# A change to a kernel

A Trainium2 kernel in raw Bass. Each change is traced through the code before it is run; then its result is given, and at the end why.

## The inputs

From the reference program:

~~~python
kernel_name = 'mk_xattn_ffn_d4_seqx_r4_f92e62'
~~~

The reference program's inputs, by name, type and shape:

~~~text
x: float32 [4, 1024, 256]
ctx_1024: float32 [4, 77, 256]
mask_1x1xSxS2_ik0: int32 [1, 1, 1024, 77]
L0_xattn_Wq: float32 [256, 256]
L0_xattn_bq: float32 [256]
L0_xattn_Wk: float32 [256, 256]
L0_xattn_bk: float32 [256]
L0_xattn_Wv: float32 [256, 256]
L0_xattn_bv: float32 [256]
L0_xattn_Wo: float32 [256, 256]
L0_xattn_bo: float32 [256]
L0_ffn_signatures_raw: float32 [64, 256]
L0_ffn_knot_values: float32 [8]
L0_ffn_temperature: float32 [1]
L0_ffn_compress_w1: float32 [256, 64]
L0_ffn_compress_b1: float32 [64]
L0_ffn_compress_w2: float32 [64, 2]
L0_ffn_compress_b2: float32 [2]
L0_ffn_spline_w1: float32 [64, 2, 16]
L0_ffn_spline_b1: float32 [64, 16]
L0_ffn_spline_w2: float32 [64, 16, 1]
L0_ffn_spline_b2: float32 [64, 1]
L0_ffn_directions: float32 [64, 256]
L0_ffn_norm_gamma: float32 [256]
L0_ffn_norm_beta: float32 [256]
L0_ffn_output_scale: float32 [1]
L1_xattn_Wq: float32 [256, 256]
L1_xattn_bq: float32 [256]
L1_xattn_Wk: float32 [256, 16]
L1_xattn_bk: float32 [16]
L1_xattn_Wv: float32 [256, 16]
L1_xattn_bv: float32 [16]
L1_xattn_Wo: float32 [256, 256]
L1_xattn_bo: float32 [256]
L1_ffn_router: float32 [256, 8]
L1_ffn_experts_gate: float32 [8, 256, 128]
L1_ffn_experts_up: float32 [8, 256, 128]
L1_ffn_experts_down: float32 [8, 128, 256]
L1_ffn_shared_gate: float32 [256, 256]
L1_ffn_shared_up: float32 [256, 256]
L1_ffn_shared_down: float32 [256, 256]
L2_xattn_w1_w: float32 [256, 256]
L2_xattn_w1_b: float32 [256]
L2_xattn_w2_w: float32 [256, 512]
L2_xattn_w2_b: float32 [256]
L2_ffn_group_centroids: float32 [8, 256]
L2_ffn_expert_centroids: float32 [32, 256]
L2_ffn_bias: float32 [32]
L2_ffn_wg: float32 [32, 256, 512]
L2_ffn_wu: float32 [32, 256, 512]
L2_ffn_wd: float32 [32, 512, 256]
L2_ffn_sg: float32 [256, 512]
L2_ffn_su: float32 [256, 512]
L2_ffn_sd: float32 [512, 256]
L3_xattn_w_out: float32 [256, 256]
L3_xattn_b_out: float32 [256]
L3_ffn_w1: float32 [1024, 256]
L3_ffn_conv_w: float32 [1024, 1, 3]
L3_ffn_conv_b: float32 [1024]
L3_ffn_w2: float32 [256, 1024]
~~~

## The kernel

This version passes the check below. Parts that the changes do not touch are left out, as marked.

~~~python
import concourse.bass as bass
from concourse import mybir
from contextlib import ExitStack
import numpy as np
f32 = mybir.dt.float32
bf16 = mybir.dt.bfloat16
i32 = mybir.dt.int32
u32 = mybir.dt.uint32
f32r = mybir.dt.float32r
ALU = mybir.AluOpType
ACT = mybir.ActivationFunctionType
AX = mybir.AxisListType.X
P = 128
B, S, D = 4, 1024, 256
KC = D // P
CTX, CTXP = 77, 80
H, DH = 16, 16
HH = H // 2
BLK = HH * CTXP // P
G = 2
TT = 4
TOK = TT * P
GT = G * TT
NT, NCL, TPC = 64, 8, 8
CH, GRID, KNOTS = 64, 16, 8
E1, DE = 8, 128
E2, G2, K2, HE = 32, 8, 4, 512
CAP = int(B * S / E2 * K2 * 1.25)
# ... lines 29 to 37 left out
NH = B * G
# ... lines 39 to 48 left out
class Sems:
    def __init__(self, nc, ctx):
        self.nc, self.ctx, self.all = nc, ctx, []
    def one(self, name):
        s = self.ctx.enter_context(self.nc.semaphore(name))
# ... lines 54 to 69 left out
def build(nc, a, out):
    top = ExitStack()
    with top:
        x1 = nc.dram_tensor("x_after_l2", (B, S, D), f32, kind="Internal").ap()
        buf = nc.dram_tensor("expert_in", (E2 * CAP, D), f32, kind="Internal").ap()
        oute = nc.dram_tensor("expert_out", (E2 * CAP, D), f32, kind="Internal").ap()
        slots = nc.dram_tensor("slots", (B * G, P, TT * K2), u32, kind="Internal").ap()
        gates = nc.dram_tensor("gates", (B * G, P, TT * K2), f32, kind="Internal").ap()
        def sbt(name, shape, dt=f32, ctx=top):
            return ctx.enter_context(nc.sbuf_tensor(name, shape, dt))
        GP = [top.enter_context(nc.psum_tensor(f"GP{g}", [P, 1024], f32)) for g in range(G)]
        SC = [top.enter_context(nc.psum_tensor(f"SC{g}", [P, 1024], f32)) for g in range(G)]
        ident = sbt("ident", [P, P])
        identb = sbt("identb", [P, P], bf16)
        onesf = sbt("onesf", [P, P])
        headof = sbt("headof", [P, HH])
        blockhead = sbt("blockhead", [P, BLK, HH])
        eps = sbt("eps", [P, 1])
        common = dict(nc=nc, a=a, sbt=sbt, GP=GP, SC=SC, ident=ident, identb=identb, onesf=onesf,
                      headof=headof, blockhead=blockhead, eps=eps, x1=x1, buf=buf, oute=oute,
                      slots=slots, gates=gates, out=out)
        scattered = [top.enter_context(nc.semaphore(f"scattered{g}")) for g in range(G)]
# ... lines 92 to 101 stand in the diff
    return ap.rearrange("p (j n) -> p j n", j=2)[:, :, 0:4 * CTXP].rearrange("p j (h k) -> p j h k", k=CTXP)[:, :, :, 0:CTX]
def heads(pr):
# ... lines 104 to 136 left out
def attention_pe(nc, pe, T, sm, n, queries, qwait, Kbd, Vbd, SC, GP, ident, identb, mask, between=None):
# ... lines 138 to 169 left out
def attention_dve(nc, dve, T, sm, n, link, SC, between=None):
    for slot in range(UNITS + 1):
        for g in range(G):
            u = slot
            if u < UNITS:
# ... lines 175 to 180 left out
                nc.vector.tensor_tensor(pr, src, bc_last(mx, CTX), ALU.subtract).then_inc(sm["shifted"][g], 1)
# ... lines 182 to 190 left out
def attention_act(nc, act, T, sm, n, GP, scale, between=None):
# ... lines 192 to 211 left out
def attention_pool(nc, pool, T, sm, n, between=None):
# ... lines 213 to 218 left out
        if between is not None:
            between(v)
# ... lines 221 to 226 stand in the diff
    w = {}
    w["raw"] = sb("raw", [P, sum(k * n for _, k, n in SPLIT_WEIGHTS)])
    at = 0
    for name, k, n in SPLIT_WEIGHTS:
        w[name] = w["raw"][:, at:at + k * n].rearrange("p (k n) -> p k n", k=k)
        at += k * n
# ... lines 233 to 236 left out
    w["before"] = sb("before", [P, P], bf16)
    w["onesb"] = sb("onesb", [P, P], bf16)
    return w
NXA = 5
# ... lines 241 to 247 left out
def attention_units():
    units, at, after = [], {}, {}
    for h in range(NH + 2):
        for layer, half in ((0, h), (1, h - 2)):
            if 0 <= half < NH:
                for u in range(UNITS):
                    at[(h + 1) * PERIOD + (EARLY if layer and half >= NH - 2 else layer * UNITS) + u] = len(units)
                    units.append((layer, half, u))
# ... lines 256 to 262 stand in the diff
            return sbt(name, shape, dt, ctx)
        def two(name, shape, dt=f32):
            return [sb(f"{name}_{g}", shape, dt) for g in range(G)]
        X = [sb(f"X{i}", [P, TT, D]) for i in range(NXA)]
        XN, XP = two("XN", [P, TT, D]), sb("XP", [P, TT, D])
        XT = sb("XT", [P, KC, TOK])
        QT, OT = two("QT", [P, KC, TOK]), two("OT", [P, KC, TOK])
# ... lines 270 to 274 left out
        router1, route2, iota32, count, ctxT, before, onesb = (W[n] for n in ("router1", "route2", "iota32", "count", "ctxT", "before", "onesb"))
# ... lines 276 to 306 left out
        HG = sb("HG", [P, TOK])
# ... lines 308 to 319 left out
        with pre:
# ... lines 321 to 323 left out
            raw, sgs, hi = (XN[0][0:NT, i, :] for i in range(3))
# ... lines 325 to 353 left out
            def _(sp):
# ... lines 355 to 365 left out
            def _(pool):
# ... lines 367 to 386 left out
            def _(dve):
# ... lines 388 to 409 left out
                nc.vector.tensor_tensor(sgs[:, :], raw[:, :], hi[:, :], ALU.add).then_inc(quant, 1)
# ... lines 411 to 424 left out
            def _(act):
# ... lines 426 to 430 left out
            def _(pe):
# ... lines 432 to 443 left out
        with rnd:
# ... lines 445 to 462 left out
            x_in, x_out = ([sm_all.one(f"t_{n}{i}") for i in range(NXA)] for n in ("x_in", "x_out"))
            xmidv = xmid.rearrange("b (g t p) d -> (b g) p t d", g=G, p=P)
# ... lines 465 to 469 left out
            with nc.Block() as block:
                @block.sync
                def _(sp):
                    def load(h):
                        if h >= NXA:
                            sp.wait_ge(x_out[h % NXA], 16 * (h // NXA))
                        sp.dma_start(X[h % NXA][:, :, :], xv[h]).then_inc(x_in[h % NXA], 16)
                    def context(b):
                        sp.wait_ge(k_psum, b)
                        sp.wait_ge(crep_ready, b)
# ... lines 480 to 486 stand in the diff
                        sp.dma_start(dst, src).then_inc(late_in, 16)
                    for e in range(NZERO):
                        sp.dma_start(buf[e * P * ZR * ZREP:(e + 1) * P * ZR * ZREP, :].rearrange("(p z r) n -> p z (r n)", p=P, r=ZR),
                                     bc_at(zeros[:, :], 1, ZREP))\
                            .then_inc(zero_in, 16)
                    for h in range(-1, NH + 3):
                        if h >= 0 and h % G == 0 and h // G + 1 < B:
                            context(h // G + 1)
                        if h >= 3:
                            store(h - 3)
# ... lines 497 to 503 stand in the diff
                    def normalise(n):
# ... lines 505 to 507 left out
                    def add_row(h, row, ready, done):
                        pool.wait_ge(ready, h + 1)
                        x = X[h % NXA][:, :, :]
                        nc.gpsimd.tensor_tensor(x, x, bc_at(row[:, :], 1, TT), add).then_inc(done, 1)
                    def add_spline(h):
# ... lines 513 to 515 left out
                        nc.gpsimd.tensor_tensor(x, x, XN[h % G][:, :, :], add).then_inc(x2_ready, 1)
# ... lines 517 to 564 left out
                def _(act):
                    def root(h, var, mv, sd, done):
                        act.wait_ge(var, h + 1)
                        nc.scalar.activation(sd[:, :], mv[:, :, 1], ACT.Sqrt, bias=eps[:, :]).then_inc(done, 1)
# ... lines 569 to 573 left out
                    def take_xt(h, ready, done):
                        act.wait_ge(ready, h + 1)
                        nc.scalar.activation(flat(XT), mid[:, :], ACT.Copy).then_inc(done, 1)
# ... lines 577 to 585 left out
                    def take_ot(n):
# ... lines 587 to 590 left out
                        nc.scalar.activation(OT[layer][:, u // TT, u % TT * P:(u % TT + 1) * P], unit_output(ptrans), ACT.Copy).then_inc(ot_ready, 1)
# ... lines 592 to 613 left out
                    def take_hidden(h):
                        act.wait_ge(hid_psum, h + 1)
                        nc.scalar.activation(HG[0:CH, :], wide[0:CH, TOK:2 * TOK], ACT.Gelu, bias=cb1c[:, :]).then_inc(hid_ready, 1)
# ... lines 617 to 676 left out
                def _(pe):
# ... lines 678 to 836 left out
                def _(dve):
# ... lines 838 to 947 left out
                    for h in range(-1, NH + 3):
                        p, c1, c2, c3, c = h + 1, h - 1, h - 2, h - 3, context_of(h)
                        for s in range(PERIOD):
# ... lines 951 to 969 left out
                            if s == 6 and p < NH:
                                if p >= G:
                                    dve.wait_ge(x_in[p % NXA], 16 * len(range(p % NXA + (NXA if p % NXA < G else 0), p + 1, NXA)))
# ... lines 973 to 1013 left out
NX = 4
NRING = 3
# ... lines 1016 to 1019 left out
def ff_steps():
    steps, gate_up, down, pending = [], {}, {}, []
    for h in range(NH + 2):
        for s in range(slots_of(h)):
# ... lines 1024 to 1026 left out
            elif s in range(5, 9) and h <= NH:
                step = ("C", h - 2, s - 5) if 0 <= h - 2 else None
# ... lines 1029 to 1034 left out
                if len(pending) > LAG_DOWN:
                    down[h, s] = pending.pop(0)
# ... lines 1037 to 1044 stand in the diff
CLOSES = [not (kind == "C" and e < FFN2 - 1 or kind == "A" and e == E1) for kind, h, e in STEPS]
TAKES = [sum(CLOSES[:q + 1]) for q in range(len(STEPS))]
# ... lines 1047 to 1050 left out
def step_of(kind, h, e):
    return STEPS.index((kind, h, e))
def ln_no(h, which):
    i = h // G
    return {1: max(1, 3 * i), 2: 3 * i + 2, 3: 3 * i + 4 - (i == LAST_I)}[which]
def split_no(h, which):
    i = h // G
    return max(1, 2 * i) if which == 1 else 2 * i + 3 - (i == LAST_I)
def ring_no(h, which):
    if which == 1:
        return h if h < 2 else 2 * h - 2
    return 2 * h + 3 if h < NH - 2 else 2 * h + 2 - (h - (NH - 2))
def ring_user(n):
    for h in range(NH):
# ... lines 1065 to 1071 stand in the diff
            return sbt("ff_" + name, shape, dt, ctx)
        def two(name, shape, dt=f32):
# ... lines 1074 to 1084 stand in the diff
        high, low = ({n: sb(f"{n}_{part}", [P, k, c], f32r) for n, k, c in SPLIT_WEIGHTS} for part in ("hi", "lo"))
        WS = (high, low)
        XTs = [[sb(f"XT{part}_{i}", [P, KC, TOK], f32r) for part in ("hi", "lo")] for i in range(NRING)]
        Hs = [[sb(f"H{part}_{i}", [P, TOK], f32r) for part in ("hi", "lo")] for i in range(2)]
        HF = two("HF", [P, TOK])
        X = two("X", [P, TT, D]) + T["X"]
        ctxN = sb("ctxN", [CTXP, D])
        w1_2, w2_2, router1, route2, b1_2c, b2_2r, bias2r, iota32, count, ctxT, before, onesb = (
            W[n] for n in ("w1_2", "w2_2", "router1", "route2", "b1_2c", "b2_2r", "bias2r", "iota32", "count", "ctxT", "before", "onesb"))
        m1 = two("m1", [P, TT])
        coef = two("coef", [P, TT, E1])
        prob = two("prob", [P, TT, E1])
        top8, idx8, idxf = two("top8", [P, TT, 8]), two("idx8", [P, TT, 8], u32), two("idxf", [P, TT, 8])
        ssq = two("ssq", [P, TT])
# ... lines 1099 to 1105 stand in the diff
        slot_in, slot_out = two("slot_in", [P, TT, K2], u32), two("slot_out", [P, TT, K2], u32)
        far, place = two("far", [P, TT, K2]), two("place", [P, TT, K2])
        xmidv, x1v = (v.rearrange("b (g t p) d -> (b g) p t d", g=G, p=P) for v in (xmid, x1))
        ctxTv = a["ctx_T"].rearrange("b (k p) n -> b p k n", p=P)
        rnd = ExitStack()
        with rnd:
            sm_all = Sems(nc, rnd)
            sm = {n: sm_all.pair("f_" + n) for n in (
                "var_ready", "sd_ready", "rstd_ready", "xn_ready", "xt_psum", "xt_ready", "xt_high", "xt_low", "q_psum", "q_ready",
# ... lines 1115 to 1117 left out
            split_high, vector_low, pool_low = (sm_all.one("f_" + n) for n in ("split_high", "vector_low", "pool_low"))
            gu_psum, silu_ready, h_mult, h_high, h_low, dn_psum, dn_taken, vchain, achain, ctx_in = (
                sm_all.one("f_" + n) for n in ("gu_psum", "silu_ready", "h_mult", "h_high", "h_low", "dn_psum", "dn_taken", "vchain", "achain", "ctx_in"))
            x_in, x_out = ([sm_all.one(f"f_{n}{i}") for i in range(NX)] for n in ("x_in", "x_out"))
            def nth(h):
                return h // G + 1
            with nc.Block() as block:
                @block.sync
                def _(sp):
                    for h in range(NX):
                        if h == G:
                            sp.wait_ge(vector_low, len(VECTOR_LOW))
                            sp.wait_ge(pool_low, len(POOL_LOW))
                        sp.dma_start(X[h][:, :, :], xmidv[h]).then_inc(x_in[h], 16)
# ... lines 1132 to 1134 left out
                    for h in range(NH + 2):
                        if h >= 3 and h - 3 < NH:
                            c = h - 3
                            sp.wait_ge(dn_taken, TAKES[step_of("C", c, FFN2 - 1)])
# ... lines 1139 to 1144 stand in the diff
                            g = c % G
                            sp.wait_ge(sm["slots_ready"][g], nth(c))
                            sp.dma_start(slots[c], slot_out[g][:, :, :].rearrange("p t k -> p (t k)")).then_inc(sm["stored"][g], 16)
                            sp.dma_start(gates[c], gk[g][:, :, :].rearrange("p t k -> p (t k)")).then_inc(sm["stored"][g], 16)
# ... lines 1149 to 1153 left out
                    sp.wait_ge(dn_taken, TAKES[step_of("C", c, FFN2 - 1)])
                    sp.dma_start(x1v[c], X[c % NX][:, :, :]).then_inc(x_out[c % NX], 16)
                    for i in range(NX):
                        sp.wait_ge(x_out[i], 16 * (NH // NX))
# ... lines 1158 to 1160 left out
                def _(pool):
                    def low_hidden(q):
                        hi, lo = Hs[q % 2]
                        pool.wait_ge(h_high, q + 1)
                        nc.gpsimd.tensor_tensor(lo[:, :], HF[q % 2][:, :], hi[:, :].bitcast(f32), ALU.subtract).then_inc(h_low, 1)
                    def add_bias(h):
                        g = h % G
                        pool.wait_ge(sm["xn_ready"][g], ln_no(h, 2))
                        x = X[h % NX][:, :, :]
                        nc.gpsimd.tensor_tensor(x, x, bc_at(b2_2r[:, :], 1, TT), ALU.add).then_inc(sm["x_bias"][g], 1)
                    def scatter(h, t, half):
# ... lines 1172 to 1174 left out
                        for k in range(half * (K2 // 2), (half + 1) * (K2 // 2)):
                            nc.gpsimd.indirect_dma_start(
# ... lines 1177 to 1189 stand in the diff
                            if s in range(0, 4) and 3 <= h <= NH + 1:
                                scatter(h - 3, s // 2 + 2, s % 2)
# ... lines 1192 to 1195 left out
                    for g in range(G):
                        pool.wait_ge(scattered[g], B * (16 * TT * K2))
                @block.scalar
                def _(act):
                    link = Chain(act, achain)
                    def root(h, which):
                        g = h % G
                        act.wait_ge(sm["var_ready"][g], ln_no(h, which))
                        nc.scalar.activation(T["sd"][g][:, :], T["mv"][g][:, :, 1], ACT.Sqrt, bias=eps[:, :]).then_inc(sm["sd_ready"][g], 1)
                    def apply(h, which):
                        g = h % G
                        act.wait_ge(sm["rstd_ready"][g], ln_no(h, which))
# ... lines 1208 to 1211 left out
                        if which == 2 and h + 1 < NH:
                            act.wait_ge(sm["xt_psum"][1 - g], ln_no(h + 1, 1))
                        if which == 3 and h >= 2:
                            act.wait_ge(scattered[g], (h // G) * (16 * TT * K2))
                        dst = T["XS"][g] if which == 3 else XN
                        for t in range(TT):
                            last = nc.scalar.activation(dst[:, t, :], X[h % NX][:, t, :], ACT.Identity, bias=T["nm"][g][:, t:t + 1],
                                                        scale=T["rstd"][g][:, t:t + 1])
                        last.then_inc(sm["xn_ready"][g], 1)
# ... lines 1221 to 1228 stand in the diff
                        nc.scalar.activation(T["XT"][g][:, :, :].rearrange("p k n -> p (k n)"), GP[1][:, :], ACT.Copy).then_inc(sm["xt_ready"][g], 1)
                    def high_xt(h, which):
                        g, n = h % G, ring_no(h, which)
                        act.wait_ge(sm["xt_ready"][g], ln_no(h, which))
                        if n >= NRING:
                            act.wait_ge(gu_psum, ring_user(n - NRING) + 1)
                        nc.scalar.activation(XTs[n % NRING][0][:, :, :], T["XT"][g][:, :, :], ACT.Copy).then_inc(sm["xt_high"][g], 1)
# ... lines 1236 to 1246 left out
                    def take_pt(h):
                        g = h % G
                        act.wait_ge(sm["pt_psum"][g], nth(h))
                        nc.scalar.activation(T["PT"][g][:, :], GP[1][0:CTXP, 0:TOK], ACT.Copy).then_inc(sm["pt_ready"][g], 1)
                    def take_ot(h):
                        g = h % G
                        act.wait_ge(sm["ot_psum"][g], nth(h))
                        nc.scalar.activation(OT[:, :, :].rearrange("p k n -> p (k n)"), GP[1][:, :], ACT.Copy).then_inc(sm["ot_ready"][g], 1)
# ... lines 1255 to 1269 left out
                        nc.scalar.activation(gk[g][:, :, :], gk[g][:, :, :], ACT.Exp).then_inc(sm["g_exp"][g], 1)
                    def silu(q):
                        act.wait_ge(gu_psum, q + 1)
                        if q >= 2:
                            act.wait_ge(h_mult, q - 1)
                        if q == 0:
                            act.wait_ge(vector_low, VECTOR_LOW.index("wsd2") + 1)
                        nc.scalar.activation(HG[q % 2][:, :], SC[q % 2][:, 0:TOK], ACT.Silu).then_inc(silu_ready, 1)
                    def hidden_high(q):
                        act.wait_ge(h_mult, q + 1)
                        if q >= 2:
                            act.wait_ge(dn_psum, q - 1)
                        nc.scalar.activation(Hs[q % 2][0][:, :], HF[q % 2][:, :], ACT.Copy).then_inc(h_high, 1)
                    def split(names):
# ... lines 1284 to 1298 stand in the diff
                            if q is not None:
                                silu(q)
# ... lines 1301 to 1337 left out
                def _(pe):
                    def gate_up(q):
                        kind, h, e = STEPS[q]
                        which = 1 if kind == "A" else 3
                        x = XTs[ring_no(h, which) % NRING]
                        if e == 0:
                            pe.wait_ge(sm["xt_low"][h % G], split_no(h, which))
                        if q >= 2:
                            pe.wait_ge(h_mult, q - 1)
# ... lines 1347 to 1354 stand in the diff
                        elif e < E1:
                            gate, up, at = "wg1", "wu1", e
                        else:
                            gate, up, at = "wsg1", "wsu1", e - E1
                        for o, n in ((0, gate), (TOK, up)):
                            for k in range(KC):
                                last = three_products(nc, SC[q % 2][:, o:o + TOK], [w[n][:, k, at * P:(at + 1) * P] for w in WS],
                                                      [v[:, k, :] for v in x], k == 0, k == KC - 1)
                        last.then_inc(gu_psum, 1)
                    def down(q):
                        kind, h, e = STEPS[q]
                        name = "wd1" if kind == "A" else "wsd2"
                        pe.wait_ge(h_low, q + 1)
                        if q == 0:
                            pe.wait_ge(pool_low, POOL_LOW.index("wd1") + 1)
# ... lines 1370 to 1375 left out
                    def transpose_xn(h, which):
                        g = h % G
                        pe.wait_ge(sm["xn_ready"][g], ln_no(h, which))
# ... lines 1379 to 1383 left out
                    def router(h):
                        g = h % G
                        pe.wait_ge(sm["xt_ready"][g], ln_no(h, 1))
                        for t in range(TT):
                            for k in range(KC):
                                last = nc.tensor.matmul(GP[1][:, t * E1:(t + 1) * E1], T["XT"][g][:, k, t * P:(t + 1) * P], router1[:, k, :],
                                                        start=k == 0, stop=k == KC - 1)
                        last.then_inc(sm["r1_psum"][g], 1)
# ... lines 1392 to 1396 left out
                                last = nc.tensor.matmul(GP[1][:, c * TOK:(c + 1) * TOK], w1_2[:, k, c * P:(c + 1) * P], T["XT"][g][:, k, :],
                                                        start=k == 0, stop=k == KC - 1)
# ... lines 1399 to 1438 left out
                                last = nc.tensor.matmul(GP[1][:, t * n:(t + 1) * n], T["XT"][g][:, k, t * P:(t + 1) * P], route2[:, k, :],
                                                        start=k == 0, stop=k == KC - 1)
                        last.then_inc(sm["r2_psum"][g], 1)
                    def places(h):
# ... lines 1443 to 1448 left out
                                nc.tensor.matmul(o, onesb[:, :], Mh[g][:, i, :], start=False, stop=i == t - 1)
                        for t in range(TT):
# ... lines 1451 to 1463 stand in the diff
                                pe.wait_ge(sm["y_taken"][c % G], nth(c))
                                transpose_xn(c, 3)
                            if s == 2 and c >= 0:
                                route(c)
                            if s == 4 and 0 <= b < NH:
                                if c >= 0:
                                    pe.wait_ge(sm["r2_taken"][c % G], nth(c))
                                elif h < NH:
                                    pe.wait_ge(sm["r1_taken"][h % G], nth(h))
# ... lines 1473 to 1484 left out
                                project_out(b, (2, 3))
# ... lines 1486 to 1491 stand in the diff
                            if (h, s) in DOWN:
# ... lines 1493 to 1502 left out
                def _(dve):
                    link = Chain(dve, vchain)
                    tt, tsc, stt = nc.vector.tensor_tensor, nc.vector.tensor_scalar, nc.vector.scalar_tensor_tensor
                    def ln_stats(h, which):
                        g, x = h % G, X[h % NX]
                        if which == 1:
                            dve.wait_ge(x_in[h % NX], 16 * (h // NX + 1))
# ... lines 1510 to 1528 left out
                    def hidden(q):
                        dve.wait_ge(silu_ready, q + 1)
# ... lines 1531 to 1536 stand in the diff
                        dve.wait_ge(dn_psum, q + 1)
                        if kind == "A" and e < E1:
# ... lines 1539 to 1545 left out
                    def router_shift(h):
                        g = h % G
                        dve.wait_ge(sm["r1_psum"][g], nth(h))
                        nc.vector.tensor_copy(prob[g][:, :, :], GP[1][:, 0:TT * E1].rearrange("p (t e) -> p t e", e=E1)).then_inc(sm["r1_taken"][g], 1)
                        dve.wait_ge(sm["r1_taken"][g], nth(h))
                        link(nc.vector.reduce_max(m1[g][:, :], prob[g][:, :, :], AX))
                        tt(prob[g][:, :, :], prob[g][:, :, :], bc_last(m1[g][:, :], E1), ALU.subtract).then_inc(sm["sub_ready"][g], 1)
# ... lines 1553 to 1570 left out
                    def softmax_shift(h):
# ... lines 1572 to 1575 left out
                        tt(T["PR0"][g][:, 0:TT, 0:CTX], src, bc_last(T["mx"][g][:, 0:TT], CTX), ALU.subtract).then_inc(sm["shifted"][g], 1)
# ... lines 1577 to 1632 left out
                    def route_picks(h):
# ... lines 1634 to 1641 left out
                        tt(gk[g][:, :, :], top8[g][:, :, 0:K2], bc_last(top8[g][:, :, 0], K2), ALU.subtract).then_inc(sm["g_sub"][g], 1)
# ... lines 1643 to 1649 left out
                    def place_slots(h):
# ... lines 1651 to 1661 left out
                        if h >= 2:
                            dve.wait_ge(scattered[g], (h // G) * (16 * TT * K2))
# ... lines 1664 to 1672 left out
                    def low_xt(h, which):
                        g = h % G
                        hi, lo = XTs[ring_no(h, which) % NRING]
                        dve.wait_ge(sm["xt_high"][g], split_no(h, which))
                        tt(lo[:, :, :], T["XT"][g][:, :, :], hi[:, :, :].bitcast(f32), ALU.subtract).then_inc(sm["xt_low"][g], 1)
                    def low_weights(names):
                        for n in names:
                            dve.wait_ge(split_high, HIGH_ORDER.index(n) + 1)
                            tt(low[n][:, :, :], W[n], high[n][:, :, :].bitcast(f32), ALU.subtract).then_inc(vector_low, 1)
                    ln_stats(0, 1)
                    low_weights(VECTOR_LOW[0:1])
                    ln_rstd(0, 1)
                    low_weights(VECTOR_LOW[1:2])
# ... lines 1686 to 1693 stand in the diff
                            if s == 3 and 0 <= b < NH:
                                ln_rstd(b, 2)
# ... lines 1696 to 1708 left out
                                softmax_norm(b)
                            if s == 12 and 0 <= b < NH:
# ... lines 1711 to 1716 stand in the diff
                                route_groups(c)
                            if s == 4 and c >= 0:
# ... lines 1719 to 1737 left out
CC = CAP // NCH
def experts(nc, a, sbt, GP, SC, ident, identb, onesf, headof, blockhead, eps, x1, buf, oute, slots, gates, out):
    ctx = ExitStack()
    with ctx:
        def two(name, shape, dt=f32):
            return [sbt(f"{name}_{i}", shape, dt, ctx) for i in range(2)]
        NW = 3
# ... lines 1745 to 1748 left out
        SG, HF = two("SG", [P, CC]), two("HF", [P, CC])
# ... lines 1750 to 1758 left out
        with rnd:
            sa = Sems(nc, rnd)
            t_psum, x_high, x_low, gu_psum, s_ready, h_mult, h_high, h_made, dn_psum, dn_taken, w_high, w_split = (
# ... lines 1762 to 1764 left out
            with nc.Block() as block:
                @block.sync
                def _(sp):
                    def load(j):
# ... lines 1769 to 1772 left out
                        if j >= 2:
                            sp.wait_ge(w_split, NW * (j - 1))
# ... lines 1775 to 1790 left out
                def _(pe):
# ... lines 1792 to 1810 left out
                    for j in range(E2):
                        i = j % 2
                        pe.wait_ge(w_split, NW * j + 2)
# ... lines 1814 to 1828 left out
                    pe.wait_ge(w_split, NW * E2)
                    down(E2 - 1)
                @block.scalar
                def _(act):
                    def weights_high(j, n):
                        if n == 0:
                            act.wait_ge(w_in[j % 2], 16 * NW * (j // 2 + 1))
                        if n == 2 and j >= 2:
                            act.wait_ge(dn_psum, j - 1)
                        nc.scalar.activation(Wsp[j % 2][0][:, n, :], Wraw[j % 2][:, n, :], ACT.Copy).then_inc(w_high, 1)
# ... lines 1839 to 1842 left out
                    def hidden_high(q):
                        h, n = q % NU // NCH, q % NCH
                        act.wait_ge(h_mult, q + 1)
# ... lines 1846 to 1855 stand in the diff
                            act.wait_ge(gu_psum, q + 1)
                            if q >= 2:
                                act.wait_ge(h_mult, q - 1)
                            nc.scalar.activation(SG[u % 2][:, :], SC[u % 2][:, 0:CC], ACT.Silu).then_inc(s_ready, 1)
# ... lines 1860 to 1862 left out
                            if u == DOWN_AT and j + 1 < E2:
                                for n in range(NW):
                                    weights_high(j + 1, n)
                @block.vector
                def _(dve):
                    def weights_low(j, n):
                        dve.wait_ge(w_high, NW * j + n + 1)
                        nc.vector.tensor_tensor(Wsp[j % 2][1][:, n, :], Wraw[j % 2][:, n, :], Wsp[j % 2][0][:, n, :].bitcast(f32), ALU.subtract)\
                            .then_inc(w_split, 1)
                    def rows_low(j, k):
                        dve.wait_ge(x_high, KC * j + k + 1)
                        nc.vector.tensor_tensor(Xsp[j % 2][1][:, k, :], GP[k][:, 0:CAP], Xsp[j % 2][0][:, k, :].bitcast(f32), ALU.subtract)\
# ... lines 1875 to 1881 left out
                    def hidden_low(q):
                        h, n = q % NU // NCH, q % NCH
# ... lines 1884 to 1893 stand in the diff
                            dve.wait_ge(s_ready, q + 1)
                            if q >= 2:
                                dve.wait_ge(h_made, q - 1)
                            nc.vector.tensor_tensor(HF[u % 2][:, :], SG[u % 2][:, :], SC[u % 2][:, 512:512 + CC], ALU.mult).then_inc(h_mult, 1)
# ... lines 1898 to 1900 left out
                            if u == DOWN_AT:
                                if j + 1 < E2:
                                    for n in range(NW):
# ... lines 1904 to 1908 left out
def layer_3(nc, a, sbt, GP, SC, ident, identb, onesf, headof, blockhead, eps, x1, buf, oute, slots, gates, out):
# ... lines 1910 to 1914 left out
    with ctx:
        def sb(name, shape, dt=f32):
            return sbt(name, shape, dt, ctx)
        def two(name, shape, dt=f32):
            return [sb(f"{name}_{g}", shape, dt) for g in range(G)]
        T = {}
# ... lines 1921 to 1946 left out
        XQ = [[sb(f"XQ{part}_{g}", [P, KC, TOK], f32r) for part in ("hi", "lo")] for g in range(G)]
        X = [two(f"X3{i}", [P, TT, D]) for i in range(2)]
# ... lines 1949 to 1960 left out
        gathered = [ctx.enter_context(nc.semaphore(f"gathered{g}")) for g in range(G)]
# ... lines 1962 to 1974 left out
        with rnd:
# ... lines 1976 to 1985 left out
            with nc.Block() as block:
                @block.sync
                def _(sp):
# ... lines 1989 to 2006 left out
                    def tokens_of_batch(g, c):
                        if c >= 2:
                            sp.wait_ge(sm["x_out"][g], 16 * (c - 1))
# ... lines 2010 to 2049 left out
                def _(pool):
# ... lines 2051 to 2083 left out
                def _(act):
# ... lines 2085 to 2162 left out
                def _(pe):
# ... lines 2164 to 2166 left out
                                last = nc.tensor.transpose(GP[g][:, c * TOK + t * P:c * TOK + (t + 1) * P], T["XN"][g][:, t, c * P:(c + 1) * P], ident[:, :])
# ... lines 2168 to 2180 left out
                            last = nc.tensor.matmul(o, T["OT"][g][:, k, t * P:(t + 1) * P], wo3[:, k, :], start=False, stop=k == KC - 1)
# ... lines 2182 to 2264 left out
                def _(dve):
# ... lines 2266 to 2294 left out
                        link(nc.vector.tensor_reduce(am[g][:, :], T["XN"][g][:, :, :], AX, ALU.max, apply_absolute_value=True))
# ... lines 2296 to 2332 left out
                    for b in range(B):
# ... lines 2334 to 2361 left out
                        for g in range(G):
                            dve.wait_ge(sm["xq_high"][g], b + 1)
                            hi, lo = (v[:, :, :].rearrange("p k n -> p (k n)") for v in XQ[g])
# ... lines 2365 to 2437 left out
~~~

## The check

Each version is built for the chip and then run in the instruction-level simulator with its race detector on. The run must end, and the outputs must be finite and agree with the reference within bounds. A version can fail by a data race, a semaphore race, a deadlock, NaN or inf, wrong values, a read of memory that it has not written, or a refusal by the build. The simulator fills memory that was never written with NaN and refuses most reads of bytes that still belong to an earlier tile.

## Change 1, to the kernel above

~~~diff
--- before.py
+++ after.py
@@ -92,10 +92,10 @@
         xmid = nc.dram_tensor("x_after_l1_attention", (B, S, D), f32, kind="Internal").ap()
         both = ExitStack()
         with both:
-            late_in, zero_in = both.enter_context(nc.semaphore("late_in")), both.enter_context(nc.semaphore("zero_in"))
+            late_in, zero_in, last_out = (both.enter_context(nc.semaphore(n)) for n in ("late_in", "zero_in", "last_out"))
             W = shared_buffers(sbt, both)
-            attention_layers(W, late_in, zero_in, xmid, **common)
-            feed_forward_layers(W, scattered, late_in, zero_in, xmid, **common)
+            attention_layers(W, late_in, zero_in, last_out, xmid, **common)
+            feed_forward_layers(W, scattered, late_in, zero_in, last_out, xmid, **common)
         experts(**common)
         layer_3(**common)
 def four_heads(ap):
@@ -221,6 +221,7 @@
 ATTENTION_SEMS = ("shifted", "scores_ready", "pt_ready", "ot_psum", "pnorm", "ot_ready", "pt_psum", "probs", "rsum")
 SPLIT_WEIGHTS = (("wg1", KC, E1 * DE), ("wu1", KC, E1 * DE), ("wd1", E1 + KC, D), ("wsg1", KC, D), ("wsu1", KC, D),
                  ("wsg2", KC, HE), ("wsu2", KC, HE), ("wsd2", FFN2, D))
+SPLIT_AT = {name: sum(k * n for _, k, n in SPLIT_WEIGHTS[:i]) for i, (name, _, _) in enumerate(SPLIT_WEIGHTS)}
 def shared_buffers(sbt, ctx):
     def sb(name, shape, dt=f32):
         return sbt(name, shape, dt, ctx)
@@ -256,7 +257,7 @@
                 after[layer, half] = len(units)
     return units, at, after
 UNIT, UNIT_AT, AFTER = attention_units()
-def attention_layers(W, late_in, zero_in, xmid, nc, a, sbt, GP, SC, ident, identb, onesf, headof, blockhead, eps, x1, buf, oute, slots, gates, out):
+def attention_layers(W, late_in, zero_in, last_out, xmid, nc, a, sbt, GP, SC, ident, identb, onesf, headof, blockhead, eps, x1, buf, oute, slots, gates, out):
     ctx = ExitStack()
     with ctx:
         def sb(name, shape, dt=f32):
@@ -480,7 +481,7 @@
                         sp.dma_start(ctxT[:, :, 0:CTX], ctxTv[b]).then_inc(ctx_in, 16)
                     def store(h):
                         sp.wait_ge(x_done, h + 1)
-                        sp.dma_start(xmidv[h], X[h % NXA][:, :, :]).then_inc(x_out[h % NXA], 16)
+                        sp.dma_start(xmidv[h], X[h % NXA][:, :, :]).then_inc(x_out[h % NXA] if h < NH - 1 else last_out, 16)
                     for h in range(G, NXA):
                         load(h)
                     for dst, src in late_loads(a, W):
@@ -497,7 +498,7 @@
                             if h - 3 + NXA < NH:
                                 load(h - 3 + NXA)
                     for i in range(NXA):
-                        sp.wait_ge(x_out[i], 16 * len(range(i, NH, NXA)))
+                        sp.wait_ge(x_out[i], 16 * len(range(i, NH - 1, NXA)))
                 @block.gpsimd
                 def _(pool):
                     add, mult = ALU.add, ALU.mult
@@ -1037,8 +1038,8 @@
             elif pending:
                 down[h, s] = pending.pop(0)
     return steps, gate_up, down
-HIGH_ORDER = ("wg1", "wu1", "wd1", "wsu2", "wsd2", "wsg1", "wsu1", "wsg2")
-VECTOR_LOW = ("wg1", "wu1", "wsu2", "wsd2", "wsg1", "wsu1")
+HIGH_ORDER = ("wg1", "wu1", "wd1", "wsg1", "wsu1", "wsu2", "wsd2", "wsg2")
+VECTOR_LOW = ("wg1", "wu1", "wsg1", "wsu1", "wsu2", "wsd2")
 POOL_LOW = ("wd1", "wsg2")
 STEPS, GATE_UP, DOWN = ff_steps()
 OPENS = [not (kind == "C" and e > 0 or kind == "A" and e > E1) for kind, h, e in STEPS]
@@ -1065,7 +1066,7 @@
         for which in (1, 3):
             if ring_no(h, which) == n:
                 return step_of("A", h, E1 + KC - 1) if which == 1 else step_of("C", h, FFN2 - 1)
-def feed_forward_layers(W, scattered, late_in, zero_in, xmid, nc, a, sbt, GP, SC, ident, identb, onesf, headof, blockhead, eps, x1, buf, oute, slots, gates, out):
+def feed_forward_layers(W, scattered, late_in, zero_in, last_out, xmid, nc, a, sbt, GP, SC, ident, identb, onesf, headof, blockhead, eps, x1, buf, oute, slots, gates, out):
     ctx = ExitStack()
     with ctx:
         def sb(name, shape, dt=f32):
@@ -1074,11 +1075,12 @@
             return [sb(f"{name}_{g}", shape, dt) for g in range(G)]
         T = {}
         at = 0
-        for name, k, copies in (("XN", TT, 1), ("XS", TT, G), ("XT", KC, G), ("QT", KC, 1), ("OT", KC, 1), ("X", TT, NX - G)):
+        for name, k, copies in (("XS", TT, G), ("XT", KC, 1), ("QT", KC, 1), ("OT", KC, 1), ("X", TT, NX - G)):
             T[name] = [W["raw"][:, at + i * TT * D:at + (i + 1) * TT * D].rearrange("p (k n) -> p k n", k=k) for i in range(copies)]
             at += copies * TT * D
-        XN, QT, OT = (T[name][0] for name in ("XN", "QT", "OT"))
-        HG = [W["raw"][:, at + i * TOK:at + (i + 1) * TOK] for i in range(2)]
+        QT, OT = (T[name][0] for name in ("QT", "OT"))
+        XN, HG = sb("XN", [P, TT, D]), two("HG", [P, TOK])
+        T["XT"] = [sb("XT0", [P, KC, TOK])] + T["XT"]
         for name, shape in (("PR0", [P, TT, CTXP]), ("PT", [CTXP, TOK]), ("stats", [P, TT, 6]), ("mv", [P, TT, 2]), ("sd", [P, TT]),
                             ("rstd", [P, TT]), ("nw", [P, TT]), ("nm", [P, TT]), ("mx", [P, TT]), ("rs0", [P, TT])):
             T[name] = two(name, shape)
@@ -1099,7 +1101,9 @@
         rsc = two("rsc", [P, TT, G2 + E2])
         gm, gmb = two("gm", [P, TT, G2]), two("gmb", [P, TT, G2])
         eqg = two("eqg", [P, TT, G2, K2])
-        oh4, ohp = two("oh4", [P, TT, K2, E2]), two("ohp", [P, TT, K2, E2])
+        LATE = SPLIT_AT["wsu2"]
+        oh4, ohp = ([W["raw"][:, LATE + i * TT * K2 * E2:LATE + (i + 1) * TT * K2 * E2].rearrange("p (t k e) -> p t k e", t=TT, k=K2)
+                     for i in range(2 * j, 2 * j + 2)] for j in range(2))
         Mh = two("Mh", [P, TT, E2], bf16)
         Mf = two("Mf", [P, TT, E2])
         gk, keep, pos, slot = two("gk", [P, TT, K2]), two("keep", [P, TT, K2]), two("pos", [P, TT, K2]), two("slot", [P, TT, K2])
@@ -1139,6 +1143,8 @@
                             sp.dma_start(x1v[c], X[c % NX][:, :, :]).then_inc(x_out[c % NX], 16)
                             if c + NX < NH:
                                 sp.wait_ge(x_out[c % NX], 16 * (c // NX + 1))
+                                if c + NX == NH - 1:
+                                    sp.wait_ge(last_out, 16)
                                 sp.dma_start(X[c % NX][:, :, :], xmidv[c + NX]).then_inc(x_in[c % NX], 16)
                         if 2 <= h:
                             c = h - 2
@@ -1177,13 +1183,14 @@
                                 buf[:, :], bass.IndirectOffsetOnAxis(ap=slot_in[g][:, t, k:k + 1], axis=0),
                                 T["XS"][g][:, t, :], None, bounds_check=E2 * CAP - 1, oob_is_err=False)\
                                 .then_inc(scattered[g], 16)
+                    pool.wait_ge(sm["xt_low"][0], split_no(0, 1))
                     for n in POOL_LOW:
                         pool.wait_ge(split_high, HIGH_ORDER.index(n) + 1)
                         nc.gpsimd.tensor_tensor(low[n][:, :, :], W[n], high[n][:, :, :].bitcast(f32), ALU.subtract).then_inc(pool_low, 1)
                     pool.wait_ge(zero_in, 16 * NZERO)
                     for h in range(NH + 2):
                         for s in range(slots_of(h)):
-                            if (h, s) in GATE_UP:
+                            if (h, s) in GATE_UP and h <= NH:
                                 low_hidden(GATE_UP[h, s])
                             if s == 4 and 1 <= h <= NH:
                                 add_bias(h - 1)
@@ -1221,8 +1228,6 @@
                     def take_xt(h, which):
                         g = h % G
                         act.wait_ge(sm["xt_psum"][g], ln_no(h, which))
-                        if h == 1 and which == 1:
-                            act.wait_ge(pool_low, POOL_LOW.index("wd1") + 1)
                         before_it = split_no(h, 1) if which == 2 else split_no(h, 3) - 1 if which == 3 else split_no(h, 1) - 1
                         if before_it:
                             act.wait_ge(sm["xt_low"][g], before_it)
@@ -1284,15 +1289,13 @@
                         for n in names:
                             nc.scalar.activation(high[n][:, :, :], W[n], ACT.Copy).then_inc(split_high, 1)
                     act.wait_ge(late_in, 16 * len(late_loads(a, W)))
-                    split(("wg1", "wu1"))
+                    split(("wg1",))
                     root(0, 1)
-                    act.wait_ge(vector_low, VECTOR_LOW.index("wg1") + 1)
                     apply(0, 1)
-                    split(("wd1",))
-                    act.wait_ge(vector_low, VECTOR_LOW.index("wu1") + 1)
+                    split(("wu1",))
                     take_xt(0, 1)
                     high_xt(0, 1)
-                    split(("wsu2", "wsd2", "wsg1", "wsu1", "wsg2"))
+                    split(HIGH_ORDER[2:])
                     for h in range(NH + 2):
                         for s in range(slots_of(h)):
                             q = GATE_UP.get((h, s))
@@ -1347,8 +1350,9 @@
                         if q == 0:
                             pe.wait_ge(vector_low, VECTOR_LOW.index("wu1") + 1)
                         if q == E1:
+                            pe.wait_ge(vector_low, VECTOR_LOW.index("wsu1") + 1)
+                        if (kind, h, e) == ("C", 0, 0):
                             pe.wait_ge(vector_low, len(VECTOR_LOW))
-                        if (kind, h, e) == ("C", 0, 0):
                             pe.wait_ge(pool_low, len(POOL_LOW))
                         if kind == "C":
                             gate, up, at = "wsg2", "wsu2", e
@@ -1451,13 +1455,13 @@
                             last = nc.tensor.matmul(GP[1][:, TT * E2:(TT + 1) * E2], onesb[:, :], Mh[g][:, t, :], start=t == 0, stop=t == TT - 1)
                         last.then_inc(sm["pos_psum"][g], 1)
                     transpose_xn(0, 1)
-                    router(0)
-                    pe.wait_ge(sm["r1_taken"][0], 1)
                     for h in range(NH + 2):
                         b, c = h - 1, h - 2
                         for s in range(slots_of(h)):
                             if (h, s) in GATE_UP:
                                 gate_up(GATE_UP[h, s])
+                            if s == 0 and h == 0:
+                                router(0)
                             if s == 1 and c >= 0:
                                 if 1 <= h - 1 and h < NH:
                                     pe.wait_ge(sm["r1_taken"][h % G], nth(h))
@@ -1486,6 +1490,8 @@
                             if s == 12 and h + 1 < NH:
                                 if 0 <= b:
                                     pe.wait_ge(sm["y_taken"][b % G], nth(b))
+                                else:
+                                    pe.wait_ge(sm["r1_taken"][0], 1)
                                 transpose_xn(h + 1, 1)
                             if s == 13 and h + 1 < NH:
                                 router(h + 1)
@@ -1531,6 +1537,11 @@
                         if q >= 2:
                             dve.wait_ge(h_low, q - 1)
                         tt(HF[q % 2][:, :], HG[q % 2][:, :], SC[q % 2][:, TOK:2 * TOK], ALU.mult).then_inc(h_mult, 1)
+                    def low_hidden(q):
+                        hi, lo = Hs[q % 2]
+                        dve.wait_ge(h_high, q + 1)
+                        dve.wait_ge(h_low, q)
+                        tt(lo[:, :], HF[q % 2][:, :], hi[:, :].bitcast(f32), ALU.subtract).then_inc(h_low, 1)
                     def take(q):
                         kind, h, e = STEPS[q]
                         x = X[h % NX]
@@ -1686,8 +1697,6 @@
                     for g in range(G):
                         link(nc.vector.memset(T["PR0"][g][:, :, :], 0.0))
                     low_xt(0, 1)
-                    low_weights(VECTOR_LOW[2:])
-                    router_shift(0)
                     for h in range(NH + 2):
                         b, c = h - 1, h - 2
                         for s in range(slots_of(h)):
@@ -1711,6 +1720,12 @@
                                 add_y(b)
                             if (h, s) in GATE_UP:
                                 hidden(GATE_UP[h, s])
+                                if h == NH + 1:
+                                    low_hidden(GATE_UP[h, s])
+                            if h == 0 and 1 <= s <= 4:
+                                low_weights(VECTOR_LOW[s + 1:s + 2])
+                            if s == 0 and h == 0:
+                                router_shift(0)
                             if s == 0 and h < NH:
                                 router_gates(h)
                             if s == 3 and c >= 0:
@@ -1846,10 +1861,11 @@
                         if q >= 2 * NU and q % NU == 0:
                             act.wait_ge(dn_psum, q // NU - 1)
                         nc.scalar.activation(Hsp[q // NU % 2][0][:, h, n * CC:(n + 1) * CC], HF[q % 2][:, :], ACT.Copy).then_inc(h_high, 1)
+                    for n in range(2):
+                        weights_high(0, n)
                     for k in range(KC):
                         rows_high(0, k)
-                    for n in range(NW):
-                        weights_high(0, n)
+                    weights_high(0, 2)
                     for j in range(E2):
                         for u in range(NU):
                             q = j * NU + u
@@ -1884,10 +1900,11 @@
                         hi_, lo_ = (v[:, h, n * CC:(n + 1) * CC] for v in Hsp[q // NU % 2])
                         dve.wait_ge(h_high, q + 1)
                         nc.vector.tensor_tensor(lo_, HF[q % 2][:, :], hi_.bitcast(f32), ALU.subtract).then_inc(h_made, 1)
+                    for n in range(2):
+                        weights_low(0, n)
                     for k in range(KC):
                         rows_low(0, k)
-                    for n in range(NW):
-                        weights_low(0, n)
+                    weights_low(0, 2)
                     for j in range(E2):
                         for u in range(NU):
                             q = j * NU + u
~~~

### Trace

1. The hunks in order.
   - New semaphore `last_out`, passed to both layer functions. The last attention store uses it, and the closing loop counts only `range(i, NH - 1, NXA)`.
   - `SPLIT_AT` gives offsets in `raw`.
   - `HIGH_ORDER` and `VECTOR_LOW` are reordered.
   - In feed-forward, `XN`, `HG` and `XT[0]` get buffers of their own. `XS`, `XT[1]`, `QT`, `OT`, `X[2..3]`, `oh4` and `ohp` lie in `raw`.
   - SP adds a wait on `last_out`.
   - Pool gains a wait on `xt_low[0]`, and leaves its `low_hidden` at h = NH+1 to Vector.
   - ACT loses three waits in `take_xt` and the prologue.
   - PE changes its weight waits and moves `router(0)`.
   - Vector moves the later `low_weights` and `router_shift(0)` into the loop.
   - Experts reorder the prologue on ACT and Vector.

2. `raw` columns, with FFN2 = 4 (HE/P, and four C slots). wg1 is 0-2048, wu1 2048-4096, wd1 4096-6656, wsg1 6656-7168, wsu1 7168-7680, wsg2 7680-8704, wsu2 8704-9728, wsd2 9728-10752. The new aliases are XS 0-2048, XT[1] 2048-3072, QT 3072-4096, OT 4096-5120, X[2] 5120-6144 and X[3] 6144-7168. oh4 is 8704-9728 and ohp 9728-10752. The shapes fit: 4·4·32 = 512 columns each, and the last ends at 10752, the total.

3. Are the weights still read when X[2] and X[3] are loaded? SP waits `vector_low` ≥ 6 and `pool_low` ≥ 2 at h == G. Every low part has then read its weight, and each followed its high part through `split_high`. These loads are covered.

4. XT[1] lies over wu1. ACT reads wu1 in `split(("wu1",))`, earlier in its own stream. Vector's read of wu1 raises `vector_low` to 2, and PE waits for that in `gate_up(0)`. ACT's `silu(0)` waits `gu_psum`, so a later `take_xt(1, 1)` follows. Losing the `pool_low` wait is harmless here, since wd1 no longer lies beneath it.

5. Does oh4 over wsu2, or ohp over wsd2, meet a live weight? They serve the second router, which comes at c = h - 2 ≥ 0. Vector wrote all its low parts by the end of h = 0, and the high parts precede those by `split_high`. This is ordered.

6. The prologue of ACT: `split(("wg1",))`, `root`, `apply(0, 1)` into the private `XN`, `split(("wu1",))`, `take_xt`, `high_xt`, then `split(HIGH_ORDER[2:])`. HIGH_ORDER counts are wg1 1, wu1 2, wd1 3, wsg1 4, wsu1 5, wsu2 6, wsd2 7, wsg2 8. Vector needs 1 before `ln_rstd(0, 1)`, and 2 after it. `apply` needs `rstd_ready`, which needs only count 1. No circle arises there. Pool's new wait is for `xt_low[0]` ≥ max(1, 0) = 1, given by `low_xt(0, 1)` ahead of Vector's loop, so Pool goes on.

7. What happens in ACT's first slot? `silu(q)` is printed and no hunk reaches it. For q == 0 it runs `act.wait_ge(vector_low, VECTOR_LOW.index("wsd2") + 1)`. In the old tuple `wsd2` had index 3, so the wait asked for 4. In the new tuple `("wg1", "wu1", "wsg1", "wsu1", "wsu2", "wsd2")` it has index 5, so the wait asks for 6.

8. Who brings `vector_low` to 6? Before the loop Vector runs `low_weights(VECTOR_LOW[0:1])` and `[1:2]`, giving 2. The line `low_weights(VECTOR_LOW[2:])` is removed. Inside the loop, `if h == 0 and 1 <= s <= 4: low_weights(VECTOR_LOW[s + 1:s + 2])` gives 3 at s = 1, 4 at s = 2, 5 at s = 3 and 6 at s = 4. So 6 needs Vector to finish slot 4 of h = 0.

9. Can Vector reach slot 4 without `silu(0)`? In each slot `hidden(GATE_UP[h, s])` stands before that `low_weights`. `hidden(0)` begins with `dve.wait_ge(silu_ready, q + 1)`, that is ≥ 1, and only `silu(0)` supplies it. The question is the slot of q = 0. The branch for A steps is in lines left out. Slots 5-8 are the C branch and give None for h < 2. An A half has E1 + KC = 10 steps, and the printed slots run to s = 13. Fourteen slots less four leave exactly 0-4 and 9-13 for ten steps. That puts q = 0 at (0, 0). Any start at s ≤ 4 gives the same result, since `hidden` stands ahead of `low_weights` even at s = 4.

10. The circle at (0, 0): PE runs `gate_up(0)` after `vector_low` ≥ 2 and raises `gu_psum` to 1. ACT passes `gu_psum` and then waits `vector_low` ≥ 6 while it stands at 2. Vector waits `silu_ready` ≥ 1 in `hidden(0)` while it stands at 0. Pool waits `h_high` ≥ 1 in `low_hidden(0)`, which ACT never gives. No other engine increments `vector_low`. The old program did all six low parts ahead of the loop, so its wait was always met.

11. Is the unwaited last store safe? It reads attention `X[7 % 5]` = X2, the third 4096-byte buffer of that context. Feed-forward allocates XN (4096), HG (2 × 2048) and then XT0, also at byte offset 8192 if freed space is reused in order. ACT writes XT0 in `take_xt(0, 1)`, and `last_out` is waited only by SP at c = 3. `x_in[0]` comes from a later load on the same SP row, also 128 partitions. On DMA engines the Trainium skill (DMA: Bandwidth & Descriptors) states that a later descriptor's completion within one queue means the earlier one has finished reading. That read is thus ordered on the chip, through `ln_stats(0, 1)`, XN and the transpose. Whether the race detector credits it is not shown, so this remains a possible race. The DRAM read of `xmidv[7]` is guarded by `last_out` ≥ 16.

12. The rest. Vector's `low_hidden` waits `h_high` ≥ q+1 and `h_low` ≥ q, so the increments from Pool and Vector stay in order. In experts, ACT and Vector take weights 0 and 1, then rows, then weight 2 in the same order. `w_split` still counts 1, 2, 3.

13. Weighing: the wait in step 7 has grown from 4 to 6, and its four missing increments stand behind the instruction it blocks. That is a circle on every schedule. The store of step 11 comes earlier in time but is a fault only if same-queue order is not credited. The forecast is a deadlock between ACT and Vector at h = 0, s = 0, with a data race on XT0 as the lesser alternative.

Verdict before the run: it deadlocks (chance of passing: 4 in 100).

### Result

The version deadlocked.

~~~text
DeadlockException: Deadlock detected!
simulate(): machine quiescent with 60 timeline(s) still parked — deadlock:
  core 0 I-10196: parked on SemWait { wait: SyncWait { sync_type: semaphore, id: 189, ant_name: Some("f_h_mult"), wait_mode: sem_ge_imm, wait_value: Some(1), wait_reg: None }, receive_overhead_ns: 29 }
  core 0 I-14037: parked on SemWait { wait: SyncWait { sync_type: semaphore, id: 190, ant_name: Some("f_silu_ready"), wait_mode: sem_ge_imm, wait_value: Some(1), wait_reg: None }, receive_overhead_ns: 7 }
~~~

## Trying a fix

Steps 7 to 10 hold: the message's `f_silu_ready` ≥ 1 is Vector in `hidden(0)`; `f_h_mult` ≥ 1 is likely PE in `gate_up(2)`. The `wsd2` wait protected `HG` when it lay in `raw` at 9216-10240. `HG` is private now, so that wait must go.

~~~diff
--- before.py
+++ after.py
@@ -1278,6 +1278,4 @@
                         if q >= 2:
                             act.wait_ge(h_mult, q - 1)
-                        if q == 0:
-                            act.wait_ge(vector_low, VECTOR_LOW.index("wsd2") + 1)
                         nc.scalar.activation(HG[q % 2][:, :], SC[q % 2][:, 0:TOK], ACT.Silu).then_inc(silu_ready, 1)
                     def hidden_high(q):
~~~

`silu(0)` then needs only `gu_psum`, so `hidden(0)` runs and Vector reaches the low parts in slots 1 to 4. XT[1] stays ordered through `gate_up(0)`, and readers of later weights keep their own waits. Two risks remain: the unwaited last store under XT0, which queue order should cover, and Vector's `low_hidden` at h = NH + 1, which the deadlock could hide and where ACT's order is left out. Both look smaller than the cure. Chance of passing: 80 in 100.

The patched version passed the check.

The run confirms the cure: the circle is gone, and nothing it hid fails the check; the patched version was not run on a chip. The patch adds no order. It gives up only a guard that private `HG` no longer needs, and keeps the rest of the change. The run does not single out the unwaited last store or Vector's `low_hidden`; it only shows that the whole passes.

## Why change 1 failed

The rule comes from the code: a wait cannot be met by increments queued behind an instruction that depends on it. Before the change the wait was needed and was met, since all six low parts preceded the loop. A chip would hang too, as the Trainium skill's page Debugging Trainium Hangs names unsatisfiable semaphore waits as a cause (not run).

The trace in hindsight. The forecast of a deadlock was right, and steps 7 to 10 decided it. Step 9 places q = 0 by counting slots in a branch that is left out, and step 2 takes FFN2 = 4 without its definition. The store of step 11 is unchanged in the patched version, and the simulator accepted it. That does not settle the chip, where the ordering rests on two things: within one queue a later descriptor's completion means the earlier one has finished reading, and the later load has to run on every DMA engine that the store uses.

To carry over. When a change reorders a tuple whose `index` sets wait values, or moves the matching increments, recompute every such wait, including those in untouched functions, and trace what each increment it counts must itself wait for. Also check whether a buffer moved out of shared memory leaves its old guard behind.
